# Hand-over from the softmax weights to the expert loop: engines, semaphores and positions of the weight broadcast and the mixed output bias

A Trainium2 kernel in raw Bass, reviewed for correctness before it was run.

## The reference

~~~python
import numpy as np
import jax
import jax.numpy as jnp
def _softmax(x, axis=-1):
    return jax.nn.softmax(x, axis=axis)
def _gelu(x):
    return jax.nn.gelu(x, approximate=True)
def _silu(x):
    return jax.nn.silu(x)
def _sigmoid(x):
    return jax.nn.sigmoid(x)
def _layernorm(x, axis=-1, eps=1e-5):
    m = jnp.mean(x, axis=axis, keepdims=True)
    v = jnp.var(x, axis=axis, keepdims=True)
    return (x - m) / jnp.sqrt(v + eps)
def _scatter_add(tgt, idx, src, axis=0):
    return tgt.at[idx].add(src)
def _segment_sum(src, seg, n):
    return jax.ops.segment_sum(src, seg, n)
kernel_name = 'mk_adj_ffn_d1_adj_256_331435'
def setup_inputs(seed: int = 0):
    np.random.seed(seed)
    _w = jnp.asarray
    def _rec_inputs():
        import jax
        import jax.numpy as jnp
        _gk = jax.random.key(seed)
        x = -0.0001546 + 1 * jax.random.normal(jax.random.fold_in(_gk, 1), (128, 128, 256), jnp.float32)
        _a = jax.random.bernoulli(jax.random.fold_in(_gk, 2), 0.125, (128, 128))
        _a = jnp.logical_or(_a, jnp.swapaxes(_a, -1, -2))
        _a = jnp.logical_or(_a, jnp.eye(128, dtype=bool))
        _af = _a.astype(jnp.float32)
        _af = _af * jax.random.uniform(jax.random.fold_in(_gk, 3), (128, 128), jnp.float32, 0.05, 0.999927)
        adj = _af
        return x, adj
    x, adj = _rec_inputs()
    def _L0_gnn_setup():
        import jax, jax.numpy as jnp
        import numpy as np
        B, N, D = (4096, 128, 256)
        key = jax.random.key(seed)
        ks = jax.random.split(key, 6)
        return {'label': jax.random.normal(ks[0], (B, N, D), dtype=jnp.float32), 'adj_in': jax.random.uniform(ks[1], (N, N), dtype=jnp.float32), 'adj_out': jax.random.uniform(ks[2], (N, N), dtype=jnp.float32), 'edge_bias': jnp.zeros((N, D), dtype=jnp.float32), 'gate_weight': jax.random.normal(ks[3], (D, 1), dtype=jnp.float32) * (6.0 / (D + 1)) ** 0.5, 'bias_gate': jnp.zeros((N, 1), dtype=jnp.float32), 'out_edge_bias': jnp.zeros((N, D), dtype=jnp.float32), 'out_gate_weight': jax.random.normal(ks[4], (D, 1), dtype=jnp.float32) * (6.0 / (D + 1)) ** 0.5, 'out_bias_gate': jnp.zeros((N, 1), dtype=jnp.float32), 'loop_gate': jax.random.normal(ks[5], (D, 1), dtype=jnp.float32) * (6.0 / (D + 1)) ** 0.5}
    _L0_gnn_all = _L0_gnn_setup()
    _L0_gnn_in = {k: v for k, v in _L0_gnn_all.items() if k in ('edge_bias', 'gate_weight', 'bias_gate', 'out_edge_bias', 'out_gate_weight', 'out_bias_gate', 'loop_gate', )}
    del _L0_gnn_all
    def _L0_ffn_setup():
        import jax, jax.numpy as jnp
        import numpy as np
        BN_EPS = 0.001
        def _bn(h, g, b, m, v):
            return g * (h - m) * jax.lax.rsqrt(v + BN_EPS) + b
        key = jax.random.key(seed)
        ks = jax.random.split(key, 8)
        B, F, Df = (256, 64, 256)
        E, H, D = (8, 256, 256)
        s1 = 1.0 / np.sqrt(Df)
        s2 = 1.0 / np.sqrt(H)
        return {'x': jax.random.normal(ks[0], (B, F, Df), jnp.float32), 'Wr': jax.random.normal(ks[1], (Df, E), jnp.float32) * s1, 'br': jnp.zeros((E,), jnp.float32), 'W1': jax.random.normal(ks[2], (E, Df, H), jnp.float32) * s1, 'b1': jnp.zeros((E, H), jnp.float32), 'g1': jnp.ones((E, H), jnp.float32), 'be1': jnp.zeros((E, H), jnp.float32), 'm1': jnp.zeros((E, H), jnp.float32), 'v1': jnp.ones((E, H), jnp.float32), 'W2': jax.random.normal(ks[3], (E, H, H), jnp.float32) * s2, 'b2': jnp.zeros((E, H), jnp.float32), 'g2': jnp.ones((E, H), jnp.float32), 'be2': jnp.zeros((E, H), jnp.float32), 'm2': jnp.zeros((E, H), jnp.float32), 'v2': jnp.ones((E, H), jnp.float32), 'Wo': jax.random.normal(ks[4], (E, H, D), jnp.float32) * s2, 'bo': jnp.zeros((E, D), jnp.float32)}
    _L0_ffn_all = _L0_ffn_setup()
    _L0_ffn_in = {k: v for k, v in _L0_ffn_all.items() if k in ('Wr', 'br', 'W1', 'b1', 'g1', 'be1', 'm1', 'v1', 'W2', 'b2', 'g2', 'be2', 'm2', 'v2', 'Wo', 'bo', )}
    del _L0_ffn_all
    return {
        "x": x,
        "adj": adj,
        "L0_gnn_edge_bias": _L0_gnn_in["edge_bias"],
        "L0_gnn_gate_weight": _L0_gnn_in["gate_weight"],
        "L0_gnn_bias_gate": _L0_gnn_in["bias_gate"],
        "L0_gnn_out_edge_bias": _L0_gnn_in["out_edge_bias"],
        "L0_gnn_out_gate_weight": _L0_gnn_in["out_gate_weight"],
        "L0_gnn_out_bias_gate": _L0_gnn_in["out_bias_gate"],
        "L0_gnn_loop_gate": _L0_gnn_in["loop_gate"],
        "L0_ffn_Wr": _L0_ffn_in["Wr"],
        "L0_ffn_br": _L0_ffn_in["br"],
        "L0_ffn_W1": _L0_ffn_in["W1"],
        "L0_ffn_b1": _L0_ffn_in["b1"],
        "L0_ffn_g1": _L0_ffn_in["g1"],
        "L0_ffn_be1": _L0_ffn_in["be1"],
        "L0_ffn_m1": _L0_ffn_in["m1"],
        "L0_ffn_v1": _L0_ffn_in["v1"],
        "L0_ffn_W2": _L0_ffn_in["W2"],
        "L0_ffn_b2": _L0_ffn_in["b2"],
        "L0_ffn_g2": _L0_ffn_in["g2"],
        "L0_ffn_be2": _L0_ffn_in["be2"],
        "L0_ffn_m2": _L0_ffn_in["m2"],
        "L0_ffn_v2": _L0_ffn_in["v2"],
        "L0_ffn_Wo": _L0_ffn_in["Wo"],
        "L0_ffn_bo": _L0_ffn_in["bo"],
    }
def reference(x, adj, L0_gnn_edge_bias, L0_gnn_gate_weight, L0_gnn_bias_gate, L0_gnn_out_edge_bias, L0_gnn_out_gate_weight, L0_gnn_out_bias_gate, L0_gnn_loop_gate, L0_ffn_Wr, L0_ffn_br, L0_ffn_W1, L0_ffn_b1, L0_ffn_g1, L0_ffn_be1, L0_ffn_m1, L0_ffn_v1, L0_ffn_W2, L0_ffn_b2, L0_ffn_g2, L0_ffn_be2, L0_ffn_m2, L0_ffn_v2, L0_ffn_Wo, L0_ffn_bo):
    import jax
    import jax.numpy as jnp
    def _L0_gnn_ref(label, adj_in, adj_out, edge_bias, gate_weight, bias_gate, out_edge_bias, out_gate_weight, out_bias_gate, loop_gate):
        import jax, jax.numpy as jnp
        import numpy as np
        B, N, D = (4096, 128, 256)
        h = label
        origin = jax.lax.stop_gradient(jnp.where(adj_in <= 0, adj_in, 1.0))
        h_in = jnp.einsum('mn,bnd->bmd', origin * adj_in, h)
        in_gate = jnp.einsum('bnd,do->bno', h, gate_weight) + bias_gate
        msg_in = (h_in + edge_bias) * jax.nn.sigmoid(in_gate)
        h_out = jnp.einsum('mn,bnd->bmd', origin.T * adj_out, h)
        out_gate = jnp.einsum('bnd,do->bno', h, out_gate_weight) + out_bias_gate
        msg_out = (h_out + out_edge_bias) * jax.nn.sigmoid(out_gate)
        lp_gate = jnp.einsum('bnd,do->bno', h, loop_gate)
        msg_loop = h * jax.nn.sigmoid(lp_gate)
        return jax.nn.relu(msg_in + msg_out + msg_loop)
    def _L0_ffn_ref(x, Wr, br, W1, b1, g1, be1, m1, v1, W2, b2, g2, be2, m2, v2, Wo, bo):
        import jax, jax.numpy as jnp
        import numpy as np
        BN_EPS = 0.001
        def _bn(h, g, b, m, v):
            return g * (h - m) * jax.lax.rsqrt(v + BN_EPS) + b
        feat = jnp.mean(x, axis=0)
        w = jax.nn.softmax(feat @ Wr + br, axis=-1)
        h = jnp.einsum('bfd,edh->bfeh', x, W1) + b1
        h = jax.nn.relu(_bn(h, g1, be1, m1, v1))
        h = jnp.einsum('bfeh,ehk->bfek', h, W2) + b2
        h = jax.nn.relu(_bn(h, g2, be2, m2, v2))
        y = jnp.einsum('bfeh,ehd->bfed', h, Wo) + bo
        return jnp.einsum('bfed,fe->bfd', y, w)
    x = x + _L0_gnn_ref(_layernorm(x, axis=-1), adj, adj, L0_gnn_edge_bias, L0_gnn_gate_weight, L0_gnn_bias_gate, L0_gnn_out_edge_bias, L0_gnn_out_gate_weight, L0_gnn_out_bias_gate, L0_gnn_loop_gate)
    x = x + _L0_ffn_ref(_layernorm(x, axis=-1), L0_ffn_Wr, L0_ffn_br, L0_ffn_W1, L0_ffn_b1, L0_ffn_g1, L0_ffn_be1, L0_ffn_m1, L0_ffn_v1, L0_ffn_W2, L0_ffn_b2, L0_ffn_g2, L0_ffn_be2, L0_ffn_m2, L0_ffn_v2, L0_ffn_Wo, L0_ffn_bo)
    return x
_drawn_inputs = setup_inputs
def setup_inputs(seed=0):
    import zlib
    import numpy as np
    out = dict(_drawn_inputs(seed))
    spreads = {'L0_gnn_edge_bias': (0.0, 0.576),
     'L0_gnn_bias_gate': (0.0, 0.61),
     'L0_gnn_out_edge_bias': (0.0, 0.57),
     'L0_gnn_out_bias_gate': (0.0, 0.64),
     'L0_ffn_br': (0.0, 0.774),
     'L0_ffn_b1': (0.0, 0.8),
     'L0_ffn_g1': (1.0, 0.6),
     'L0_ffn_be1': (0.0, 0.8),
     'L0_ffn_m1': (0.0, 0.8),
     'L0_ffn_v1': (1.0, 0.6),
     'L0_ffn_b2': (0.0, 0.8),
     'L0_ffn_g2': (1.0, 0.6),
     'L0_ffn_be2': (0.0, 0.8),
     'L0_ffn_m2': (0.0, 0.8),
     'L0_ffn_v2': (1.0, 0.6),
     'L0_ffn_bo': (0.0, 0.689)}
    factors = {'L0_ffn_Wr': 8.0}
    for name, (base, spread) in spreads.items():
        noise = np.random.default_rng([zlib.crc32(name.encode()), seed]).standard_normal(out[name].shape)
        drawn = base * np.exp(spread * noise) if base else spread * noise
        out[name] = jnp.asarray(drawn.astype(out[name].dtype))
    for name, factor in factors.items():
        out[name] = (out[name] * factor).astype(out[name].dtype)
    return out
~~~

## The kernel before

This version passed the check below.

Parts that the change does not touch are left out, as marked.

~~~python
from contextlib import ExitStack
import concourse.bass as bass
from concourse import mybir
ALU = mybir.AluOpType
ACT = mybir.ActivationFunctionType
AX_X = mybir.AxisListType.X
F32 = mybir.dt.float32
F32R = mybir.dt.float32r
P = 128
LN_EPS = 1e-5
BN_EPS = 1e-3
def adj_ffn_kernel(
    nc: bass.Bass,
    x: bass.AP,
    adj: bass.AP,
    edge_bias: bass.AP,
    gate_weight: bass.AP,
    bias_gate: bass.AP,
    out_edge_bias: bass.AP,
    out_gate_weight: bass.AP,
    out_bias_gate: bass.AP,
    loop_gate: bass.AP,
# ... lines 23 to 39 left out
):
    B, N, D = x.shape
    E = W1.shape[0]
    Q = 4
    NQ = B // Q
    KC = D // P
    R = Q * N
    QD = Q * D
    RING = 4
    NG = 3
    NL = 3
    N_CONST, N_LATE = 7, 13
    N_WARM = 24
    assert N == P and D == W1.shape[2] == 2 * P and R == 512 and NQ % RING == 0
    assert NQ // RING == E, "phase A splits one expert's weights in each turn of its loop"
    x1_dram = nc.dram_tensor("x1_scratch", [NQ, N, QD], F32, kind="Internal").ap()
    with ExitStack() as ctx:
        def sb(name, shape, dt=F32):
            return ctx.enter_context(nc.sbuf_tensor(name, shape, dt))
        def sem(name):
            return ctx.enter_context(nc.semaphore(name))
        WCOLS = KC * D
        HW = KC * R
        EC = E * KC
        GR = NG * KC + NG
# ... lines 65 to 83 left out
        w_soft = sb("w_soft", [P, E])
        w_bcast = sb("w_bcast", [P, E, N])
        wT = sb("wT", [E, N])
        bo_mix = sb("bo_mix", [P, D])
        with ExitStack() as side_s:
            def sbs(name, shape, dt=F32):
                return side_s.enter_context(nc.sbuf_tensor(name, shape, dt))
# ... lines 91 to 107 left out
        with ExitStack() as side_a:
            def sba(name, shape, dt=F32):
                return side_a.enter_context(nc.sbuf_tensor(name, shape, dt))
# ... lines 111 to 142 left out
        bank = ctx.enter_context(nc.psum_tensor("bank", [P, 8, 512], F32))
        flat = bank[:, :, :].rearrange("p k c -> p (k c)")
        hT_ps = flat[:, 0:HW].rearrange("p (c q n) -> p c q n", c=KC, q=Q)
        gate_ps = bank[:, 6, 0:Q * NG].rearrange("p (q g) -> p q g", g=NG)
        xT_ps = flat[:, 6 * 512:8 * 512].rearrange("p (c q n) -> p c q n", c=KC, q=Q)
        y_ps = flat[:, 6 * 512:8 * 512].rearrange("p (q d) -> p q d", q=Q)
        s_const = sem("constants_loaded")
        s_late = sem("late_constants_loaded")
# ... lines 151 to 164 left out
        s_w = [sem(f"w_loaded{i}") for i in range(NL)]
        s_whi = sem("w_hi_ready")
        s_wlo = sem("w_lo_ready")
        s_bn6 = [sem("x_stats"), sem("x1_stats")]
        s_mv = [sem("x_mean_var"), sem("x1_mean_var")]
        s_step = [sem("rsqrt1_step"), sem("rsqrt2_step")]
        s_rs = [sem("rstd1_ready"), sem("rstd2_ready")]
        s_h = sem("h_ready")
        s_hT_ps = sem("h_transposed")
        s_hT = sem("hT_ready")
        s_gate_ps = sem("gate_logits")
        s_gate = sem("gates_ready")
        s_msg = sem("messages_ready")
        s_t1 = sem("in_message_gated")
        s_t2 = sem("out_message_added")
        s_t3 = sem("loop_message_added")
        s_x1 = sem("x1_ready")
        s_x1st = [sem(f"x1_stored{i}") for i in range(2)]
        s_x2 = sem("x2_ready")
        s_x2last = sem("last_x2_ready")
        s_acc = sem("x2_summed")
        s_fold = sem("sum_folded_step")
        s_soft = sem("softmax_dve_step")
        s_featT = sem("feat_transposed")
        s_logit = sem("logits_ready")
        s_expo = sem("expo_ready")
        s_wT = sem("w_transposed")
        s_mix = sem("bo_mix_psum_ready")
        s_bc = sem("w_broadcast_psum_ready")
        s_wb = sem("w_broadcast_ready")
        s_xb = [sem(f"x1_loaded{i}") for i in range(2)]
        s_x2b = sem("x2_normed")
        s_xT = sem("x2_transposed")
        s_xh = sem("x2T_hi_ready")
        s_xl = sem("x2T_lo_ready")
        s_res = sem("residual_ready")
        s_l1 = sem("layer1_psum")
        s_z1 = sem("layer1_relu")
        s_h1h = sem("h1_hi_ready")
        s_h1l = sem("h1_lo_ready")
        s_l2 = sem("layer2_psum")
        s_z2 = sem("layer2_relu")
        s_z2w = sem("layer2_weighted")
        s_h2h = sem("h2_hi_ready")
        s_h2l = sem("h2_lo_ready")
        s_l3 = sem("layer3_summed")
        s_yT = sem("yT_ready")
        s_y = sem("y_transposed")
        s_out = sem("out_ready")
        s_outst = sem("out_stored")
        block = ctx.enter_context(nc.Block())
        def exists(k, j):
            return not isinstance(k, int) or 0 <= RING * k + j < NQ
        def is_last_quad(k, j):
            return isinstance(k, int) and RING * k + j == NQ - 1
        def fill(turn, steps=range(-3, RING)):
            for j in steps:
                turn(0, j)
        def middle(eng, turn):
# ... lines 224 to 229 left out
        def tiles(eng, tile):
# ... lines 231 to 234 left out
            tile(NQ - 1, NQ // 2 - 1, 1)
        def is_first(t):
            return isinstance(t, int) and t == 0
        def is_last(t):
            return isinstance(t, int) and t == NQ - 1
        def before(t, e, lag):
            if e >= lag:
                return t, e - lag
            return None if is_first(t) else (t - 1, e - lag + E)
        def unit(t, e):
            return t * E + e
# ... lines 246 to 250 left out
        def _(sp):
# ... lines 252 to 270 left out
            def turn(k, j):
# ... lines 272 to 278 left out
                if 0 <= j < NL:
                    if not (isinstance(k, int) and k == 0):
                        sp.wait_ge(s_wlo, (k - 1) * NL + j + 1)
                    sp.dma_start(w_raw[:, j, :].rearrange("p (a c h) -> p a c h", a=1, c=KC),
# ... lines 283 to 296 left out
            def store(t, par):
                sp.wait_ge(s_out, t + 1)
                sp.dma_start(out[bass.ds(t * Q, Q), :, :].rearrange("b n d -> n b d"),
                             x1_in[par][:]).then_inc(s_outst, 16)
            def tile(t, half, par):
                if not is_first(t):
                    store(t - 1, 1 - par)
                    if not is_last(t):
# ... lines 305 to 310 left out
        def _(pool):
# ... lines 312 to 315 left out
            nc.gpsimd.memset(gate_rows[:], 0.0).then_inc(s_fill, 1)
            pool.wait_ge(s_ident0, 1)
            nc.gpsimd.affine_select(out=ident[:], in_=ident[:], compare_op=ALU.not_equal, fill=1.0, base=0,
                                    pattern=[[-1, P]], channel_multiplier=1).then_inc(s_ident, 1)
            nc.gpsimd.memset(acc[:], 0.0).then_inc(s_acc, 1)
            pool.wait_ge(s_fill, 4)
            def rsqrt(which, i, mv, rstd, shift):
                nc.gpsimd.tensor_tensor(neg_mu[:, which], mv[:, :, 0], neg_one[:],
                                        ALU.mult).then_inc(s_step[which], 1)
                nc.gpsimd.tensor_scalar(var_eps[:, which], mv[:, :, 1], LN_EPS, None,
                                        ALU.add).then_inc(s_step[which], 1)
                pool.wait_ge(s_step[which], i * 3 + 2)
                nc.gpsimd.tensor_tensor(rstd, var_eps[:, which], neg_half[:, 0:Q],
                                        ALU.pow).then_inc(s_step[which], 1)
                pool.wait_ge(s_step[which], i * 3 + 3)
                nc.gpsimd.tensor_tensor(shift, neg_mu[:, which], rstd, ALU.mult).then_inc(s_rs[which], 1)
            def turn(k, j):
                s = k * RING + j
                if exists(k, j + 2):
                    slot = (j + 2) % RING
                    pool.wait_ge(s_mv[0], s + 3)
                    if exists(k, j + 1):
                        pool.wait_ge(s_rs[0], s + 2)
                    if exists(k, j - 2):
                        pool.wait_ge(s_h, s - 1)
                    rsqrt(0, s + 2, mv1[:, slot], rstd1[:, slot], shift1[:, slot])
                if exists(k, j - 1):
                    pool.wait_ge(s_mv[1], s)
                    if exists(k, j - 2):
                        pool.wait_ge(s_rs[1], s - 1)
                    cols = bass.ds((s - 1) * Q, Q)
                    rsqrt(1, s - 1, mv2[:, (j - 1) % RING], rstd2[:, cols], shift2[:, cols])
                if exists(k, j - 2) and not is_last_quad(k, j - 2) and not is_last_quad(k, j - 1):
                    pool.wait_ge(s_x2, s - 1)
                    pool.wait_ge(s_acc, s - 1)
                    nc.gpsimd.tensor_tensor(acc[:], acc[:], x2_buf[:, j % 2].rearrange("p q d -> p (q d)"),
                                            ALU.add).then_inc(s_acc, 1)
                if exists(k, j) and 1 <= j <= NL:
                    pool.wait_ge(s_whi, k * NL + j)
                    cols = bass.ds(k * WCOLS, WCOLS)
                    nc.gpsimd.tensor_tensor(w_lo[:, j - 1, cols], w_raw[:, j - 1, :],
                                            w_hi[:, j - 1, cols].bitcast(F32), ALU.subtract).then_inc(s_wlo, 1)
            def bn_rsqrt():
                pool.wait_ge(s_bnvar, 1)
                nc.gpsimd.tensor_tensor(bn_rstd[:].rearrange("p l c -> p (l c)"),
                                        bn_var[:].rearrange("p l c -> p (l c)"), neg_half[:],
                                        ALU.pow).then_inc(s_bnrstd, 1)
            fill(turn, range(-3, 1))
            bn_rsqrt()
            fill(turn, range(1, RING))
            middle(pool, turn)
            drain(turn)
            def residual(t, par):
                pool.wait_ge(s_x2b, t + 1)
                nc.gpsimd.tensor_tensor(x1_in[par][:], x1_in[par][:],
                                        bo_mix[:, None, :].to_broadcast([P, Q, D]), ALU.add).then_inc(s_res, 1)
            pool.wait_ge(s_wb, 3)
            residual(0, 0)
            def tile(t, half, par):
                if not is_last(t):
                    residual(t + 1, 1 - par)
            tiles(pool, tile)
        @block.scalar
        def _(act):
            small = [
                (gate_rows[0:KC, :], gate_weight.rearrange("(c p) o -> c (p o)", p=P)),
                (gate_rows[KC:2 * KC, :], out_gate_weight.rearrange("(c p) o -> c (p o)", p=P)),
                (gate_rows[2 * KC:3 * KC, :], loop_gate.rearrange("(c p) o -> c (p o)", p=P)),
                (gate_rows[NG * KC:NG * KC + 1, :], bias_gate.rearrange("p o -> o p")),
                (gate_rows[NG * KC + 1:NG * KC + 2, :], out_bias_gate.rearrange("p o -> o p")),
                (edge_raw[:, 0, :], edge_bias),
                (edge_raw[:, 1, :], out_edge_bias),
            ]
            assert len(small) == N_CONST
            act.wait_ge(s_fill, 4)
            for dst, src in small:
                act.dma_start(dst, src).then_inc(s_const, 16)
            def x_hi(t, par):
                act.wait_ge(s_xT, t + 1)
                nc.scalar.activation(xh[par][:], xT_ps.rearrange("p c q n -> p (c q n)"),
                                     ACT.Copy).then_inc(s_xh, 1)
            def gate_in(s, j, p):
                act.wait_ge(s_msg, s * 2 + p + 1)
                for q in (2 * p, 2 * p + 1):
                    ins = nc.scalar.activation(t_buf[:, j % 2, q, :], bank[:, 2 + p, (q % 2) * D:(q % 2 + 1) * D],
                                               ACT.Copy, scale=gates[:, j % 2, q, 0:1])
                ins.then_inc(s_t1, 1)
            def weight_hi(k, j):
                act.wait_ge(s_w[j - 1], k * 16 + 16)
                nc.scalar.activation(w_hi[:, j - 1, bass.ds(k * WCOLS, WCOLS)], w_raw[:, j - 1, :],
                                     ACT.Copy).then_inc(s_whi, 1)
            def turn(k, j):
                s = k * RING + j
                if exists(k, j):
                    act.wait_ge(s_gate, s + 1)
                    if exists(k, j - 2):
                        act.wait_ge(s_x1, s - 1)
                    gate_in(s, j, 0)
                if exists(k, j + 1):
                    act.wait_ge(s_hT_ps, s + 2)
                    if exists(k, j):
                        act.wait_ge(s_gate_ps, s + 1)
                    nc.scalar.activation(hT[:].rearrange("p c q n -> p (c q n)"), flat[:, 0:HW],
                                         ACT.Copy).then_inc(s_hT, 1)
                if is_last_quad(k, j):
                    x_hi(0, 0)
                if exists(k, j):
                    gate_in(s, j, 1)
                if exists(k, j + 2):
                    slot = (j + 2) % RING
                    act.wait_ge(s_rs[0], s + 3)
                    if exists(k, j - 2):
                        act.wait_ge(s_x1, s - 1)
                    for q in range(Q):
                        ins = nc.scalar.activation(h_ring[:, slot, q, :], x_ring[:, slot, q, :], ACT.Identity,
# ... lines 431 to 434 left out
                if exists(k, j + 1):
                    act.wait_ge(s_gate_ps, s + 2)
                    if exists(k, j - 1):
                        act.wait_ge(s_x1, s)
                    nc.scalar.activation(gates[:, (j + 1) % 2], gate_ps,
                                         ACT.Sigmoid).then_inc(s_gate, 1)
                if is_last_quad(k, j):
                    weight_hi(k, j)
                    act.wait_ge(s_bn, 4)
                    relu(0, 0, 0)
                if exists(k, j - 1):
                    act.wait_ge(s_rs[1], s)
                    if exists(k, j - 3):
                        act.wait_ge(s_acc, s - 1)
                    for q in range(Q):
                        col = bass.ds((s - 1) * Q + q, 1)
# ... lines 451 to 454 left out
                    if not is_last_quad(k, j - 1):
                        ins.then_inc(s_x2, 1)
                if exists(k, j) and 1 <= j <= NL and not is_last_quad(k, j):
                    weight_hi(k, j)
            def norm(t, half, par):
                act.wait_ge(s_xb[par], half * 16 + 16)
                if not is_first(t):
                    act.wait_ge(s_xT, t)
                for q in range(Q):
                    col = bass.ds(t * Q + q, 1)
                    ins = nc.scalar.activation(x2_in[:, q, :], x1_in[par][:, q, :], ACT.Identity,
                                               bias=shift2[:, col], scale=rstd2[:, col])
                ins.then_inc(s_x2b, 1)
            def relu(layer, t, e):
                ready, z, used, done = ((s_l1, z1, s_h1l, s_z1), (s_l2, z2, s_h2l, s_z2))[layer]
                for c in range(KC):
                    act.wait_ge(ready, unit(t, e) * KC + c + 1)
                    if c == 0 and not (is_first(t) and e == 0):
                        act.wait_ge(used, unit(t, e))
                    i = e * KC + c
                    nc.scalar.activation(z[:, c * R:(c + 1) * R], bank[:, 2 * layer + c, :], ACT.Relu,
                                         bias=bn_shift[:, layer, i:i + 1],
                                         scale=bn_scale[:, layer, i:i + 1]).then_inc(done, 1)
            def yT_copy(t):
                act.wait_ge(s_l3, unit(t, E))
                nc.scalar.activation(yT[:].rearrange("p c q n -> p (c q n)"), flat[:, 4 * 512:6 * 512],
                                     ACT.Copy).then_inc(s_yT, 1)
            def softmax_exp():
                act.wait_ge(s_soft, 2)
                nc.scalar.activation(expo[:], bank[:, 4, 0:E], ACT.Exp, bias=neg_max[:],
                                     accum_out=expo_sum[:]).then_inc(s_expo, 1)
            act.wait_ge(s_fill, 4)
            nc.scalar.activation(expo[:, 0:1], ones[:, 0:1], ACT.Sigmoid)
            fill(turn)
            middle(act, turn)
            drain(turn, range(RING))
            nc.scalar.activation(expo[:, 0:1], ones[:, 0:1], ACT.Exp)
            drain(turn, range(RING, RING + 2))
            relu(0, 0, 1)
            softmax_exp()
            relu(1, 0, 0)
            def tile(t, half, par):
                for e in range(E):
                    if e == 2 and not is_first(t):
                        yT_copy(t - 1)
                    if e == 5 and not is_last(t):
                        norm(t + 1, half + par, 1 - par)
                    if e == 6 and not is_last(t):
                        if not is_first(t):
                            act.wait_ge(s_l1, unit(t, 0) * KC)
                        x_hi(t + 1, 1 - par)
                    if not (is_first(t) and e < 2):
                        relu(0, t, e)
                    if before(t, e, 1) and not (is_first(t) and e == 1):
                        relu(1, *before(t, e, 1))
            tiles(act, tile)
            relu(1, NQ - 1, E - 1)
            yT_copy(NQ - 1)
        @block.vector
        def _(dve):
            dve.wait_ge(s_adj_in, 16)
            nc.vector.tensor_scalar(adj_min[:], adj_sb[:], 0.0, None, ALU.min).then_inc(s_setup, 1)
            dve.wait_ge(s_setup, 1)
            nc.vector.scalar_tensor_tensor(origin[:], adj_sb[:], 0.0, adj_min[:], ALU.is_gt,
                                           ALU.add).then_inc(s_setup, 1)
            dve.wait_ge(s_setup, 2)
            nc.vector.tensor_tensor(in_mat[:], origin[:], adj_sb[:], ALU.mult).then_inc(s_setup, 1)
            dve.wait_ge(s_adjT, 1)
            nc.vector.tensor_tensor(out_matT[:], bank[:, 7, 0:P], origin[:], ALU.mult).then_inc(s_mats, 1)
            dve.wait_ge(s_inT, 1)
            nc.vector.tensor_copy(in_matT[:], bank[:, 5, 0:P]).then_inc(s_mats, 1)
            dve.wait_ge(s_ident, 1)
            nc.vector.tensor_copy(ident_r[:], ident[:]).then_inc(s_mats, 1)
# ... lines 528 to 539 left out
            def turn(k, j):
# ... lines 541 to 547 left out
                if here:
                    for p in range(2):
                        if is_last_quad(k, j) and p == 1:
                            x_lo(0, 0)
                        dve.wait_ge(s_t1, s * 2 + p + 1)
                        for q in (2 * p, 2 * p + 1):
                            t = t_buf[:, j % 2, q, :]
                            ins = nc.vector.scalar_tensor_tensor(
                                t, bank[:, 4 + p, (q % 2) * D:(q % 2 + 1) * D], gates[:, j % 2, q, 1:2], t,
                                ALU.mult, ALU.add)
                        ins.then_inc(s_t2, 1)
# ... lines 559 to 596 left out
            dve.wait_ge(s_gateT, 1)
            nc.vector.tensor_copy(gate_cols[:], bank[:, 6, 0:GR]).then_inc(s_mats, 1)
            dve.wait_ge(s_mats, 5)
            nc.vector.tensor_tensor(edge_lo[:], edge_raw[:], edge_hi[:].bitcast(F32),
                                    ALU.subtract).then_inc(s_mats, 1)
            fill(turn, range(-1, 0))
            G_, BE, M_, V_, B_ = range(5)
            dve.wait_ge(s_bnT, 1)
            nc.vector.tensor_copy(bn_cols[:].rearrange("p l i c -> p (l i c)"),
                                  bank[:, 7, 0:10 * EC]).then_inc(s_setup, 1)
            dve.wait_ge(s_setup, 4)
            nc.vector.tensor_scalar(bn_var[:], bn_cols[:, :, V_, :], BN_EPS, None, ALU.add).then_inc(s_bnvar, 1)
# ... lines 609 to 628 left out
            def split2(t, e):
                i = unit(t, e)
                dve.wait_ge(s_z2, i * KC + KC)
                z = z2[:].rearrange("p (a n) -> p a n", n=N)
                nc.vector.tensor_tensor(z, z, w_bcast[:, e:e + 1, :].to_broadcast([P, KC * Q, N]),
                                        ALU.mult).then_inc(s_z2w, 1)
                dve.wait_ge(s_z2w, i + 1)
# ... lines 636 to 640 left out
            def output(t, par):
                dve.wait_ge(s_y, t + 1)
                dve.wait_ge(s_res, t + 1)
                nc.vector.tensor_tensor(x1_in[par][:], y_ps, x1_in[par][:], ALU.add).then_inc(s_out, 1)
            drain(turn)
            split1(0, 0)
            dve.wait_ge(s_x2, NQ - 1)
            dve.wait_ge(s_acc, NQ - 1)
            nc.vector.tensor_tensor(acc[:], acc[:], x2_buf[:, (NQ - 2) % 2].rearrange("p q d -> p (q d)"),
                                    ALU.add).then_inc(s_acc, 1)
            dve.wait_ge(s_acc, NQ)
            nc.vector.tensor_tensor(acc[:, 0:2 * D], acc[:, 0:2 * D], acc[:, 2 * D:4 * D],
                                    ALU.add).then_inc(s_fold, 1)
            dve.wait_ge(s_fold, 1)
            nc.vector.tensor_tensor(acc[:, 0:D], acc[:, 0:D], acc[:, D:2 * D], ALU.add).then_inc(s_fold, 1)
            dve.wait_ge(s_featT, 1)
            nc.vector.tensor_scalar(featT[:], bank[:, 5, 0:D], 1.0 / B, None, ALU.mult).then_inc(s_soft, 1)
            dve.wait_ge(s_logit, 1)
            nc.vector.tensor_reduce(neg_max[:], bank[:, 4, 0:E], AX_X, ALU.max, negate=True).then_inc(s_soft, 1)
            dve.wait_ge(s_expo, 1)
            nc.vector.reciprocal(expo_inv[:], expo_sum[:]).then_inc(s_soft, 1)
            dve.wait_ge(s_soft, 3)
            nc.vector.tensor_scalar(w_soft[:], expo[:], expo_inv[:], None, ALU.mult).then_inc(s_soft, 1)
            dve.wait_ge(s_soft, 4)
            nc.vector.tensor_tensor(w_diag[:], ident[:, None, :].to_broadcast([P, E, N]),
                                    w_soft[:, :, None].to_broadcast([P, E, N]), ALU.mult).then_inc(s_soft, 1)
            split1(0, 1)
            dve.wait_ge(s_x1st[0], 16 * (NQ // 2))
            dve.wait_ge(s_x1st[1], 16 * (NQ // 2))
            half = E // 2 * N
            dve.wait_ge(s_bc, 1)
            nc.vector.tensor_copy(w_bcast[:, 0:E // 2].rearrange("p e n -> p (e n)"),
                                  flat[:, 4 * 512:4 * 512 + half]).then_inc(s_wb, 1)
            dve.wait_ge(s_wb, 1)
            split2(0, 0)
            dve.wait_ge(s_bc, 2)
            nc.vector.tensor_copy(w_bcast[:, E // 2:].rearrange("p e n -> p (e n)"),
                                  flat[:, 5 * 512:5 * 512 + half]).then_inc(s_wb, 1)
            dve.wait_ge(s_wT, 1)
            nc.vector.tensor_copy(wT[:], bank[0:E, 6, 0:P]).then_inc(s_soft, 1)
            dve.wait_ge(s_mix, 1)
            nc.vector.tensor_copy(bo_mix[:], bank[:, 7, 0:D]).then_inc(s_wb, 1)
            def tile(t, half, par):
                for e in range(E):
                    if e == 3 and not is_first(t):
                        output(t - 1, 1 - par)
                    if e == 6 and not is_last(t):
                        x_lo(t + 1, 1 - par)
                    if not (is_first(t) and e < 2):
                        split1(t, e)
                    if before(t, e, 1) and not (is_first(t) and e == 1):
                        split2(*before(t, e, 1))
            tiles(dve, tile)
            split2(NQ - 1, E - 1)
            output(NQ - 1, 1)
        @block.tensor
        def _(pe):
            pe.wait_ge(s_adj_in, 16)
            pe.wait_ge(s_ident, 1)
            nc.tensor.transpose(bank[:, 7, 0:P], adj_sb[:], ident[:]).then_inc(s_adjT, 1)
            pe.wait_ge(s_setup, 3)
            nc.tensor.transpose(bank[:, 5, 0:P], in_mat[:], ident[:]).then_inc(s_inT, 1)
            for _ in range(N_WARM):
                nc.tensor.matmul(bank[:, 0, 0:P], ident[:], ident[:], start=True, stop=True)
            pe.wait_ge(s_const, 16 * N_CONST)
            nc.tensor.transpose(bank[:, 6, 0:GR], gate_rows[:], ident[0:GR, 0:GR]).then_inc(s_gateT, 1)
            def bn_transposes():
                pe.wait_ge(s_late, 16 * N_LATE)
                for layer in range(2):
                    for i in range(5):
                        o = (layer * 5 + i) * EC
                        ins = nc.tensor.transpose(bank[:, 7, o:o + EC], bn_rows[:, layer, i, :],
                                                  ident[0:EC, 0:EC])
                ins.then_inc(s_bnT, 1)
            def x_transposes(t):
                pe.wait_ge(s_x2b, t + 1)
                for c in range(KC):
                    for q in range(Q):
                        ins = nc.tensor.transpose(xT_ps[:, c, q, :], x2_in[:, q, c * P:(c + 1) * P], ident[:])
                ins.then_inc(s_xT, 1)
            def messages(s, k, j, p):
                if p == 0:
# ... lines 723 to 727 left out
                for i, matT in enumerate((in_matT, out_matT)):
                    dst = bank[:, 2 + 2 * i + p, :].rearrange("p (q d) -> p q d", q=2)
                    nc.tensor.matmul(dst, matT[:], moving, start=True, stop=False)
                    nc.tensor.matmul(dst, ident_r[:], edge_hi[:, i:i + 1, :].to_broadcast([P, 2, D]),
# ... lines 732 to 735 left out
            def turn(k, j):
# ... lines 737 to 753 left out
                if exists(k, j + 1):
                    pe.wait_ge(s_hT, s + 2)
                    if isinstance(k, int) and s == -1:
                        pe.wait_ge(s_mats, 6)
                    if exists(k, j):
# ... lines 759 to 761 left out
                    for q in range(Q):
                        for c in range(KC):
                            ins = nc.tensor.matmul(gate_ps[:, q, :], hT[:, c, q, :], gate_cols[:, c:NG * KC:KC],
                                                   start=False, stop=(q == Q - 1 and c == KC - 1),
                                                   skip_group_check=True)
                    ins.then_inc(s_gate_ps, 1)
# ... lines 768 to 773 left out
            def layer(n, e, h, dst, hi, lo, lo_ready, first=True, last=True):
                for c in range(KC):
                    rows = slice(c * R, (c + 1) * R)
                    nc.tensor.matmul(dst, w_at(w_hi, n, e, c, h), hi[:, rows], start=(first and c == 0),
                                     stop=False)
                    nc.tensor.matmul(dst, w_at(w_lo, n, e, c, h), hi[:, rows], start=False, stop=False)
                if h == 0:
                    pe.wait_ge(*lo_ready)
                for c in range(KC):
                    rows = slice(c * R, (c + 1) * R)
                    ins = nc.tensor.matmul(dst, w_at(w_hi, n, e, c, h), lo[:, rows], start=False,
                                           stop=(last and c == KC - 1))
                return ins
            def layer1(t, par, e):
                if e == 0:
                    pe.wait_ge(s_xh, t + 1)
                for h in range(KC):
                    if before(t, e, 1):
                        pe.wait_ge(s_z1, unit(t, e - 1) * KC + h + 1)
                    layer(0, e, h, bank[:, h, :], xh[par][:], xl[par][:],
                          (s_xl, t + 1)).then_inc(s_l1, 1)
            def layer2(t, e):
                i = unit(t, e)
                pe.wait_ge(s_h1h, i + 1)
                for h in range(KC):
                    if before(t, e, 1):
                        pe.wait_ge(s_z2, (i - 1) * KC + h + 1)
                    layer(1, e, h, bank[:, 2 + h, :], h1h[:, e % 2], h1l[:, e % 2],
                          (s_h1l, i + 1)).then_inc(s_l2, 1)
            def layer3(t, e):
                pe.wait_ge(s_h2h, unit(t, e) + 1)
                if e == 0 and not is_first(t):
                    pe.wait_ge(s_yT, t)
                for h in range(KC):
                    ins = layer(2, e, h, bank[:, 4 + h, :], h2h, h2l, (s_h2l, unit(t, e) + 1),
                                first=(e == 0), last=(e == E - 1))
                ins.then_inc(s_l3, 1)
# ... lines 811 to 816 left out
            def logits():
                pe.wait_ge(s_t2, 2 * NQ)
                pe.wait_ge(s_fold, 2)
                for c in range(KC):
                    nc.tensor.matmul(bank[:, 5, c * P:(c + 1) * P], acc[:, c * P:(c + 1) * P], ident[:],
                                     start=(c == 0), stop=False, skip_group_check=True)
                for q in range(Q):
                    pe.wait_ge(s_x2last, q + 1)
                    for c in range(KC):
                        ins = nc.tensor.matmul(bank[:, 5, c * P:(c + 1) * P],
                                               x2_buf[:, (NQ - 1) % 2, q, c * P:(c + 1) * P], ident[:],
                                               start=False, stop=(q == Q - 1 and c == KC - 1),
                                               skip_group_check=True)
                ins.then_inc(s_featT, 1)
                pe.wait_ge(s_soft, 1)
                dst = bank[:, 4, 0:E]
                nc.tensor.matmul(dst, ones[0:1, :], br_sb[:], start=True, stop=False)
                for c in range(KC):
                    ins = nc.tensor.matmul(dst, featT[:, c * P:(c + 1) * P], wr_sb[:, c, :], start=False,
                                           stop=(c == KC - 1))
                ins.then_inc(s_logit, 1)
            def spread_w():
                pe.wait_ge(s_soft, 5)
                for i in range(2):
                    nc.tensor.matmul(bank[:, 4 + i, :], ones[:],
                                     w_diag[:, 4 * i:4 * i + 4, :].rearrange("p e n -> p (e n)"),
                                     start=True, stop=True).then_inc(s_bc, 1)
                nc.tensor.transpose(bank[0:E, 6, 0:P], w_soft[:], ident[:]).then_inc(s_wT, 1)
            def mix_bo():
                pe.wait_ge(s_soft, 6)
                nc.tensor.matmul(bank[:, 7, 0:D], wT[:], bo_sb[:], start=True, stop=True).then_inc(s_mix, 1)
                pe.wait_ge(s_wb, 2)
            def tile(t, half, par):
                for e in range(E):
                    if e == 3 and not is_first(t):
                        y_transposes(t - 1)
                    if e == 6 and not is_last(t):
                        if not is_first(t):
                            pe.wait_ge(s_out, t)
                        else:
                            pe.wait_ge(s_xl, 1)
                            pe.wait_ge(s_wb, 3)
                        x_transposes(t + 1)
                    if is_first(t) and e == 2:
                        logits()
                    layer1(t, par, e)
                    if is_first(t) and e == 2:
                        spread_w()
                    if before(t, e, 1):
                        layer2(*before(t, e, 1))
                    if is_first(t) and e == 2:
                        mix_bo()
                    if before(t, e, 2):
                        layer3(*before(t, e, 2))
            tiles(pe, tile)
            layer2(NQ - 1, E - 1)
            layer3(NQ - 1, E - 2)
            layer3(NQ - 1, E - 1)
            y_transposes(NQ - 1)
_INS = ['x', 'adj', 'L0_gnn_edge_bias', 'L0_gnn_gate_weight', 'L0_gnn_bias_gate', 'L0_gnn_out_edge_bias',
        'L0_gnn_out_gate_weight', 'L0_gnn_out_bias_gate', 'L0_gnn_loop_gate', 'L0_ffn_Wr', 'L0_ffn_br', 'L0_ffn_W1',
        'L0_ffn_b1', 'L0_ffn_g1', 'L0_ffn_be1', 'L0_ffn_m1', 'L0_ffn_v1', 'L0_ffn_W2', 'L0_ffn_b2', 'L0_ffn_g2',
        'L0_ffn_be2', 'L0_ffn_m2', 'L0_ffn_v2', 'L0_ffn_Wo', 'L0_ffn_bo']
_OUTS = [((128, 128, 256), 'float32')]
def kernel(**inputs):
    import numpy as _np
    import concourse.bacc as _bacc
    from concourse import mybir as _mybir
    from concourse.bass_utils import run_bass_kernel_spmd as _run
    nc = _bacc.Bacc("TRN2", target_bir_lowering=False, num_devices=1)
    arrays, args = {}, []
    for name in _INS:
        a = _np.ascontiguousarray(inputs[name])
        arrays[f"in_{name}_dram"] = a
        args.append(nc.dram_tensor(f"in_{name}_dram", a.shape, _mybir.dt.from_np(a.dtype), kind="ExternalInput").ap())
    for i, (shape, dtype) in enumerate(_OUTS):
        dt = _mybir.dt.from_np(_np.dtype(dtype))
        args.append(nc.dram_tensor(f"out_{i}_dram", shape, dt, kind="ExternalOutput").ap())
    adj_ffn_kernel(nc, *args)
    r = _run(nc, [arrays], core_ids=[0])
    got = tuple(r.results[0][f"out_{i}_dram"] for i in range(len(_OUTS)))
    return got[0]
~~~

## The change

The change shortens the serial stretch on VectorE where the softmax weights are spread over the partitions before the expert phase reaches its steady rhythm. ScalarE now evacuates the second half of the broadcast weights while VectorE evacuates the first. The small matmul that mixes the output biases, and the copy of its result, move later, where they are off the critical path. The old three-step counter `s_wb` becomes one semaphore per half plus `s_bo` for the mixed bias.

~~~diff
--- before.py
+++ after.py
@@ -190,9 +190,10 @@
         s_expo = sem("expo_ready")
         s_wT = sem("w_transposed")
         s_mix = sem("bo_mix_psum_ready")
         s_bc = sem("w_broadcast_psum_ready")
-        s_wb = sem("w_broadcast_ready")
+        s_wb = [sem(f"w_broadcast_ready{i}") for i in range(2)]
+        s_bo = sem("bo_mix_ready")
         s_xb = [sem(f"x1_loaded{i}") for i in range(2)]
         s_x2b = sem("x2_normed")
         s_xT = sem("x2_transposed")
         s_xh = sem("x2T_hi_ready")
@@ -368,9 +369,9 @@
             def residual(t, par):
                 pool.wait_ge(s_x2b, t + 1)
                 nc.gpsimd.tensor_tensor(x1_in[par][:], x1_in[par][:],
                                         bo_mix[:, None, :].to_broadcast([P, Q, D]), ALU.add).then_inc(s_res, 1)
-            pool.wait_ge(s_wb, 3)
+            pool.wait_ge(s_bo, 1)
             residual(0, 0)
             def tile(t, half, par):
                 if not is_last(t):
                     residual(t + 1, 1 - par)
@@ -492,8 +493,11 @@
             drain(turn, range(RING, RING + 2))
             relu(0, 0, 1)
             softmax_exp()
             relu(1, 0, 0)
+            act.wait_ge(s_bc, 2)
+            nc.scalar.activation(w_bcast[:, E // 2:].rearrange("p e n -> p (e n)"), bank[:, 5, :],
+                                 ACT.Copy).then_inc(s_wb[1], 1)
             def tile(t, half, par):
                 for e in range(E):
                     if e == 2 and not is_first(t):
                         yT_copy(t - 1)
@@ -666,21 +670,16 @@
                                     w_soft[:, :, None].to_broadcast([P, E, N]), ALU.mult).then_inc(s_soft, 1)
             split1(0, 1)
             dve.wait_ge(s_x1st[0], 16 * (NQ // 2))
             dve.wait_ge(s_x1st[1], 16 * (NQ // 2))
-            half = E // 2 * N
             dve.wait_ge(s_bc, 1)
             nc.vector.tensor_copy(w_bcast[:, 0:E // 2].rearrange("p e n -> p (e n)"),
-                                  flat[:, 4 * 512:4 * 512 + half]).then_inc(s_wb, 1)
-            dve.wait_ge(s_wb, 1)
+                                  bank[:, 4, :]).then_inc(s_wb[0], 1)
+            dve.wait_ge(s_wb[0], 1)
             split2(0, 0)
-            dve.wait_ge(s_bc, 2)
-            nc.vector.tensor_copy(w_bcast[:, E // 2:].rearrange("p e n -> p (e n)"),
-                                  flat[:, 5 * 512:5 * 512 + half]).then_inc(s_wb, 1)
+            dve.wait_ge(s_wb[1], 1)
             dve.wait_ge(s_wT, 1)
             nc.vector.tensor_copy(wT[:], bank[0:E, 6, 0:P]).then_inc(s_soft, 1)
-            dve.wait_ge(s_mix, 1)
-            nc.vector.tensor_copy(bo_mix[:], bank[:, 7, 0:D]).then_inc(s_wb, 1)
             def tile(t, half, par):
                 for e in range(E):
                     if e == 3 and not is_first(t):
                         output(t - 1, 1 - par)
@@ -689,8 +688,11 @@
                     if not (is_first(t) and e < 2):
                         split1(t, e)
                     if before(t, e, 1) and not (is_first(t) and e == 1):
                         split2(*before(t, e, 1))
+                    if is_first(t) and e == 3:
+                        dve.wait_ge(s_mix, 1)
+                        nc.vector.tensor_copy(bo_mix[:], bank[:, 7, 0:D]).then_inc(s_bo, 1)
             tiles(dve, tile)
             split2(NQ - 1, E - 1)
             output(NQ - 1, 1)
         @block.tensor
@@ -844,9 +846,8 @@
                 nc.tensor.transpose(bank[0:E, 6, 0:P], w_soft[:], ident[:]).then_inc(s_wT, 1)
             def mix_bo():
                 pe.wait_ge(s_soft, 6)
                 nc.tensor.matmul(bank[:, 7, 0:D], wT[:], bo_sb[:], start=True, stop=True).then_inc(s_mix, 1)
-                pe.wait_ge(s_wb, 2)
             def tile(t, half, par):
                 for e in range(E):
                     if e == 3 and not is_first(t):
                         y_transposes(t - 1)
@@ -854,19 +855,22 @@
                         if not is_first(t):
                             pe.wait_ge(s_out, t)
                         else:
                             pe.wait_ge(s_xl, 1)
-                            pe.wait_ge(s_wb, 3)
+                            pe.wait_ge(s_bo, 1)
                         x_transposes(t + 1)
                     if is_first(t) and e == 2:
                         logits()
+                    if is_first(t) and e == 3:
+                        mix_bo()
                     layer1(t, par, e)
                     if is_first(t) and e == 2:
                         spread_w()
                     if before(t, e, 1):
                         layer2(*before(t, e, 1))
                     if is_first(t) and e == 2:
-                        mix_bo()
+                        pe.wait_ge(s_wb[0], 1)
+                        pe.wait_ge(s_wb[1], 1)
                     if before(t, e, 2):
                         layer3(*before(t, e, 2))
             tiles(pe, tile)
             layer2(NQ - 1, E - 1)
~~~

## The check

The check is the build for the chip, then a run in the instruction-level simulator with its race detector on. The run must end, and the outputs must be finite and agree with the reference within bounds. The ways it can end:

A. it passes
B. a data race: two accesses to the same memory (SBUF, PSUM or DRAM) that nothing orders, a PSUM bank conflict among them
C. a semaphore race: a wait that different increments can meet, or an increment or clear that is not ordered with a wait and can change what the wait sees
D. deadlock or hang: instructions wait on each other for ever, whether the build finds the cycle, the simulator stops, or the run times out
E. NaN or inf turns up in an output or on the way
F. wrong values: finite, but they differ from the reference by more than the check allows
G. a read of memory that was never written or still holds another tile's data, or an access out of bounds
H. the build refuses the kernel: no space, an operand or instruction that the hardware rules do not allow, or a check of the builder such as low-precision accumulation
I. the chip stops the program with an error

## The review, before the run

The riskiest parts are the order of each engine's stream in tile 0, and banks 4 to 7 changing owners.

**Bank 4.** `spread_w` writes it and raises `s_bc` to 1. VectorE copies it after `dve.wait_ge(s_bc, 1)` and raises `s_wb[0]`. The next PE write is `layer3(0, 0)`, which now follows `pe.wait_ge(s_wb[0], 1)`. Ordered.

**Bank 5.** The second `spread_w` matmul raises `s_bc` to 2. ScalarE reads it after `act.wait_ge(s_bc, 2)` and raises `s_wb[1]`. PE passes `pe.wait_ge(s_wb[1], 1)` before `layer3(0, 0)`. Until then PE writes only bank 6 (the `w_soft` transpose) and banks 2 and 3 (`layer2(0, 1)`). ScalarE on bank 5 and VectorE on bank 4 are in different banks.

**Bank 6.** VectorE copies `wT` after `s_wT` and raises `s_soft` to 6. `mix_bo` waits for 6, so `x_transposes(1)`, later on PE, is ordered behind that read.

**Bank 7.** Earlier reads by `x_hi(0, 0)` and `x_lo(0, 0)` are closed by PE's `s_xh` and `s_xl` waits in `layer1`. `mix_bo` writes the bank at e = 3. VectorE reads it after `s_mix`, and `x_transposes(1)` at e = 6 waits for `s_bo`. No PE write falls between.

**`w_bcast`.** The two halves are disjoint: experts 0 to 3 from VectorE, 4 to 7 from ScalarE. `split2(0, 0)` follows the `s_wb[0]` wait. VectorE takes `dve.wait_ge(s_wb[1], 1)` before its tile loop, so `split2(0, 4)` onward is ordered across engines. The tensor is allocated on the outer stack before the scoped buffers are, so they do not share its bytes.

**`bo_mix`, `wT`, `bo_sb`.** Pool reads `bo_mix` only after `s_bo`. `wT` is covered by `s_soft` 6. `bo_sb` is now read slightly later, but the shown writers between the old and new positions only refill expert buffers already in use. Its allocation is in a hidden part.

**Deadlock walk in tile 0.**
- PE: `layer1(0)`, `layer1(1)`, `layer2(0, 0)`, `logits`, `layer1(2)`, `spread_w`, `layer2(0, 1)`, the `s_wb` waits, `layer3(0, 0)`, `mix_bo`, `layer1(3)`.
- ScalarE: `relu(0, 0, 1)`, `softmax_exp`, `relu(1, 0, 0)`, the copy, `relu(0, 0, 2)`. PE's `layer1(2)` needs layer-1 relus only through expert 1. `spread_w` needs `s_soft` 5, which depends on `softmax_exp`. Neither needs anything behind ScalarE's new wait.
- VectorE: the wait for `s_wb[1]` needs `spread_w` and `relu(1, 0, 0)`, both upstream. `s_soft` 6 comes before VectorE's tile loop, so `mix_bo` gets it without `split1(0, 2)`. The `s_mix` wait at e = 3 is behind work that PE issues after `mix_bo`, so it is already on its way.
- Pool's `residual(0, 0)` needs `s_bo`. The first consumer of `s_res` is `output(0, ...)` at t = 1, e = 3. No cycle.

**Semaphore counts.** `s_wb[0]`, `s_wb[1]` and `s_bo` each get one increment from one engine and are waited for at 1. `s_soft` still reaches 6, from VectorE alone. The new steps inside `tile` are guarded by `is_first(t)`, true only for the peeled Python-integer tile, so loop trips do not repeat them. Two more semaphores stay below the 256 on the core, of which some are reserved.

**Shapes and numerics.** `E // 2 * N` is 4 × 128 = 512, one full fp32 bank, so `bank[:, 4, :]` and `bank[:, 5, :]` match the old slices. The ScalarE Copy is fp32 to fp32 from PSUM, which ScalarE may read. The arithmetic does not change. Removing the local `half` leaves no visible user, since `tile` takes its own parameter.

**Least trusted place.** It is the move of `mix_bo` past `layer3(0, 0)`, where PE loses its early wait for `s_soft` 6. `layer3(0, 0)` touches only banks 4 and 5, `h2h`, `h2l` and the weights, and it has its own waits. A use of `s_wb` in a hidden line would break the build, but every visible use was converted.

Chances: A 91%, B 3%, C 1%, D 2%, E 0.5%, F 1%, G 0.5%, H 0.8%, I 0.2%.

Forecast: A.

## The result

The version passed the check.

## Why

The version passed: the run ended, the race detector reported nothing, and the values stayed within bounds. No run with a part left out is shown. The slips named below are therefore read from the code and were not run.

**Bank 5 between ScalarE and TensorE.** This is the tightest place. `spread_w` raises `s_bc` to 2, and ScalarE copies the bank after `act.wait_ge(s_bc, 2)`. The next TensorE write to bank 5 is `layer3(0, 0)`. That call waits for `s_h2h`, which VectorE, as the names tell (the line is left out), raises in `split2(0, 0)`, before it looks at `s_wb[1]`. So `s_h2h` proves that bank 4 has been read, because `split2(0, 0)` comes after the bank 4 copy and its wait. It says nothing about bank 5. What orders the ScalarE read is `pe.wait_ge(s_wb[1], 1)`, placed just before `layer3`. Deleting the old `pe.wait_ge(s_wb, 2)` without this replacement would have left the read and the matmul unordered, a data race on one bank.

**One semaphore per half.** Two engines now report the two halves. On a single counter, ScalarE's increment could have met a wait for 1 before VectorE's copy was done. `split2(0, 0)` might then have multiplied by values of `w_bcast` not yet written. With `s_wb[0]`, `s_wb[1]` and `s_bo`, each wait for 1 has exactly one increment that can meet it.

**Where the ScalarE copy stands.** It follows `softmax_exp()` and `relu(1, 0, 0)`. `spread_w` waits for `s_soft` 5, which VectorE reaches only after `s_expo`. Had the new wait stood before `softmax_exp()`, ScalarE would have waited for `s_bc` while `s_bc` needed the later exponential: a deadlock. The relus that `layer1(0, par, 2)` and `layer2(0, 1)` need also stand ahead of the wait.

**Where `bo_mix` is copied.** On TensorE, `mix_bo()` runs at e = 3, before `layer1` of that trip. On VectorE the copy closes the body of e = 3, after `split1(0, 3)` and `split2(0, 2)`. What they take from TensorE, through ScalarE's relus, is `layer1(0, par, 3)` and `layer2(0, 2)`, both of the same TensorE trip; any wait for the reuse of their output buffers is in left-out lines. TensorE's `pe.wait_ge(s_bo, 1)` at e = 6 therefore finds the copy on its way. Had the copy closed e = 6 instead, VectorE would first have met `x_lo(t + 1, 1 - par)`. That works on what `x_transposes(1)` writes (its body is left out), and `x_transposes(1)` stands behind TensorE's wait for `s_bo`: a cycle.

**Banks 6 and 7.** `mix_bo` waits for `s_soft` 6, so VectorE has read `w_soft` transposed out of bank 6 before `x_transposes(1)` reuses it. The `s_bo` wait covers bank 7.

**Second half of `w_bcast`.** VectorE first needs it in `split2(0, 4)` and takes `dve.wait_ge(s_wb[1], 1)` well before. A second path exists: TensorE passes `s_wb[1]` before `mix_bo`, and VectorE waits for `s_mix` at e = 3. Whether the version would pass on that path alone was not run.

**Values.** `E // 2 * N` is 512, so `bank[:, 4, :]` and `bank[:, 5, :]` cover the same columns as the old slices, and the ScalarE Copy is fp32 to fp32.

The evidence does not settle whether the version is faster. Placement and lifetime of `bo_sb` depend on lines left out; the pass shows only that this run met no fault there.

## On a chip

By the Trainium skill's PSUM page, two engines on one bank and quadrant at once raise an error and can corrupt data. The code's semaphores order each hand-over of banks 4 to 7 that the change touches, so nothing seen here should collide, but no chip run is shown. Whether the move saves time on a chip is also open.

## The review in hindsight

The forecast was right. The deciding step was the walk through tile 0 in each engine's own order: it placed ScalarE's new wait behind `softmax_exp` and `relu(1, 0, 0)`, put `mix_bo` ahead of `layer1(3)`, and found nothing upstream that needed what came after.

For bank 5 the review named the right line, `pe.wait_ge(s_wb[1], 1)`. It did not say that `layer3(0, 0)`'s own `s_h2h` wait covers bank 4 only, which is what makes that line indispensable.

Its least trusted place was the move of `mix_bo` past `layer3(0, 0)`, closed with the remark that `layer3(0, 0)` "has its own waits". For bank 5 the waits inside `layer3` are not enough; the separate `s_wb[1]` wait, which the review had named under bank 5, carries the order. The conclusion stands because that wait is there. The remark on `bo_sb` leaned on shown writers while its allocation is in a left-out part, which the review did say.

## What to carry to other kernels

When a copy out of PSUM moves to another engine, find the next writer of that bank and ask which wait proves that this particular engine has finished; a wait met through the old engine may cover only its own share. When one counter becomes a hand-over from two engines, give each its own semaphore, so that a wait for 1 has one possible source. For every wait inserted into an in-order stream, list what its increment needs and check that none of it stands later in that same stream. The Trainium skill's PSUM page gives the unit to guard: bank and quadrant, whatever the addresses.
